# A change to a kernel

A Trainium2 kernel in Tile for eight cores. Each change is traced through the code before it is run; then its result is given, and at the end why.

## The inputs

From the reference program:

~~~python
kernel_name = 'mk_adaln_d1_jaxref_r8_272dc4'
~~~

The reference program's inputs, by name, type and shape, before any split over the cores:

~~~text
L0_attn_x: bfloat16 [8, 256, 256]
L0_attn_rms1_w: bfloat16 [256]
L0_attn_rms2_w: bfloat16 [256]
L0_attn_Wq: bfloat16 [256, 1536]
L0_attn_Wk: bfloat16 [256, 1536]
L0_attn_Wv: bfloat16 [256, 3072]
L0_attn_Wa: bfloat16 [256, 32]
L0_attn_Wb: bfloat16 [256, 32]
L0_attn_Wg: bfloat16 [256, 3072]
L0_attn_dt_bias: bfloat16 [32]
L0_attn_A_log: bfloat16 [32]
L0_attn_conv_q_w: bfloat16 [1536, 4]
L0_attn_conv_k_w: bfloat16 [1536, 4]
L0_attn_conv_v_w: bfloat16 [3072, 4]
L0_attn_gnorm_w: bfloat16 [96]
L0_attn_Wo: bfloat16 [3072, 256]
L0_attn_W1: bfloat16 [256, 704]
L0_attn_W3: bfloat16 [256, 704]
L0_attn_W2: bfloat16 [704, 256]
L0_ffn_gate_w: bfloat16 [256, 8]
L0_ffn_w1: bfloat16 [8, 256, 128]
L0_ffn_b1: bfloat16 [8, 128]
L0_ffn_w2: bfloat16 [8, 128, 256]
L0_ffn_b2: bfloat16 [8, 256]
L0_ffn_shared_w1: bfloat16 [256, 256]
L0_ffn_shared_b1: bfloat16 [256]
L0_ffn_shared_w2: bfloat16 [256, 256]
L0_ffn_shared_b2: bfloat16 [256]
L0_c: bfloat16 [8, 256]
L0_wmod: bfloat16 [256, 1536]
~~~

## The kernel

This version passes the check below. Parts that the changes do not touch are left out, as marked.

~~~python
from contextlib import ExitStack
from concourse import bass, mybir
F32 = mybir.dt.float32
BF = mybir.dt.bfloat16
I32 = mybir.dt.int32
AF = mybir.ActivationFunctionType
ALU = mybir.AluOpType
AX = mybir.AxisListType
# ... lines 9 to 15 stand in the diff
LN_EPS = 1e-5
def input_shard_spec():
    return {
        "L0_attn_x": (CORES, None, None),
        "L0_c": (CORES, None),
    }
def kernel(tc, ins, outs):
    nc = tc.nc
    out = outs[0][:, :, :]
    ins = {k: v[tuple(slice(None) for _ in v.shape)] for k, v in ins.items()}
    es = ExitStack()
    with es:
        const = es.enter_context(tc.tile_pool(name="const", bufs=1))
        work = es.enter_context(tc.tile_pool(name="work", bufs=2))
        grp = es.enter_context(tc.tile_pool(name="grp", bufs=1))
        rot = es.enter_context(tc.tile_pool(name="rot", bufs=3))
        psum = es.enter_context(tc.tile_pool(name="psum", bufs=2, space=bass.MemoryType.PSUM))
        _body(tc, nc, ins, out, const, work, grp, rot, psum)
def _body(tc, nc, ins, out, const, work, grp, rot, psum):
    NOSYNC = mybir.DependencyInfo(mybir.DependencyClass.NoSync, mybir.DependencyReason.DATA)
    V, S, G, PE = nc.vector, nc.scalar, nc.gpsimd, nc.tensor
    class Bank:
        def __init__(self, shape, dtype=F32, tag="d", bufs=4):
            self.t = psum.tile(shape, dtype, name="ps_" + tag, tag=tag, bufs=bufs)
            self.last = None
        def mm(self, o, lhsT, rhs, start=True, stop=True):
            i = PE.matmul(o, lhsT=lhsT, rhs=rhs, start=start, stop=stop, skip_group_check=True)
            self._chain(i)
        def tr(self, o, in_, ident):
            self._chain(PE.transpose(o, in_, ident))
        def _chain(self, i):
            if self.last is not None:
                tc.add_manual_dep(i.ins, self.last, NOSYNC, reason="bank order")
            self.last = i.ins.name
    def rsqrt(x, n, tag):
        y = work.tile([128, n], F32, name=tag + "y", tag=f"rsy{n}")
        t = work.tile([128, n], F32, name=tag + "t", tag=f"rst{n}")
        V.tensor_scalar(y[:].bitcast(I32), x.bitcast(I32), -0.5, 1597463007.0, ALU.mult, ALU.add)
        for it in range(3):
            V.tensor_tensor(t[:], x, y[:], ALU.mult)
            V.scalar_tensor_tensor(t[:], t[:], -0.5, y[:], ALU.mult, ALU.mult)
            V.scalar_tensor_tensor(x if it == 2 else y[:], t[:], 1.5, y[:], ALU.add, ALU.mult)
    def bc(ap, shape):
        return ap.to_broadcast(shape)
    xt = const.tile([128, 2, 256], BF, name="xt")
# ... lines 61 to 67 stand in the diff
    wab = const.tile([128, 2, 64], BF, name="wab")
    nc.sync.dma_start(out=wab[:, :, 0:32], in_=ins["L0_attn_Wa"].rearrange("(k p) n -> p k n", p=128))
    nc.sync.dma_start(out=wab[:, :, 32:64], in_=ins["L0_attn_Wb"].rearrange("(k p) n -> p k n", p=128))
    rms1 = const.tile([128, 2], BF, name="rms1")
    nc.sync.dma_start(out=rms1[:], in_=ins["L0_attn_rms1_w"].rearrange("(k p) -> p k", p=128))
    cwqk_in = const.tile([16, 2, 2, 192], BF, name="cwqk_in")
    nc.sync.dma_start(out=cwqk_in[:, 0], in_=ins["L0_attn_conv_k_w"].rearrange("(h r c) k -> h r (c k)", r=2, c=DK))
    nc.sync.dma_start(out=cwqk_in[:, 1], in_=ins["L0_attn_conv_q_w"].rearrange("(h r c) k -> h r (c k)", r=2, c=DK))
# ... lines 76 to 78 left out
    nc.sync.dma_start(out=dtb[:], in_=bc(ins["L0_attn_dt_bias"].unsqueeze(0), [128, 32]))
    alog = const.tile([128, 32], BF, name="alog")
    nc.sync.dma_start(out=alog[:], in_=bc(ins["L0_attn_A_log"].unsqueeze(0), [128, 32]))
# ... lines 82 to 85 left out
    def group_weights(g):
        wqk = grp.tile([128, 2, 2, 4, 2, 64], BF, name="wqk", bufs=2)
        st = grp.tile([128, 2, 2, 384], BF, name="wst", bufs=1)
        nc.sync.dma_start(out=st[:, 0], in_=wk_d[:, :, g * 384:(g + 1) * 384])
        nc.sync.dma_start(out=st[:, 1], in_=wq_d[:, :, g * 384:(g + 1) * 384])
        V.memset(wqk[:, :, :, :, :, 48:64], 0.0)
        for w in range(2):
            for k in range(2):
                V.tensor_copy(out=wqk[:, k, w, :, :, 0:48], in_=st[:, w, k].rearrange("p (h r c) -> p h r c", r=2, c=DK))
        wv = grp.tile([128, 2, 768], BF, name="wv", bufs=2)
        wg = grp.tile([128, 2, 768], BF, name="wg", bufs=2)
        nc.sync.dma_start(out=wv[:], in_=wv_d[:, :, g * 768:(g + 1) * 768])
        nc.sync.dma_start(out=wg[:], in_=wg_d[:, :, g * 768:(g + 1) * 768])
        return wqk, wv, wg
    gw = {0: group_weights(0), 1: group_weights(1)}
    wo = const.tile([128, 24, 256], BF, name="wo")
    wo_d = ins["L0_attn_Wo"].rearrange("(i p) n -> p i n", p=128)
    for i in range(2):
        nc.sync.dma_start(out=wo[:, i * 12:(i + 1) * 12], in_=wo_d[:, i * 12:(i + 1) * 12])
    gnw = const.tile([128, 3], BF, name="gnw")
    gn_d = ins["L0_attn_gnorm_w"].unsqueeze(1)
# ... lines 107 to 112 left out
    ident = const.tile([128, 128], BF, name="ident")
    G.affine_select(out=ident[:], in_=ones[:], pattern=[[1, 128]], compare_op=ALU.is_equal, fill=0.0, base=0, channel_multiplier=-1)
    triu = const.tile([128, 128], BF, name="triu")
    G.affine_select(out=triu[:], in_=ones[:], pattern=[[1, 128]], compare_op=ALU.is_ge, fill=0.0, base=0, channel_multiplier=-1)
    sfx = const.tile([128, 128], BF, name="sfx")
    G.affine_select(out=sfx[:], in_=ones[:], pattern=[[-1, 128]], compare_op=ALU.is_ge, fill=0.0, base=-1, channel_multiplier=1)
    blk1 = const.tile([128, 2], BF, name="blk1")
    V.memset(blk1[:], 0.0)
    V.memset(blk1[0:64, 0:1], 1.0)
    V.memset(blk1[64:128, 1:2], 1.0)
# ... lines 123 to 148 stand in the diff
    dL = [const.tile([128, 128], BF, name=f"dL{c}") for c in range(2)]
    dR = [const.tile([128, 32, 128], BF, name=f"dR{c}", tag=f"dR{c}") for c in range(2)]
    for c in range(2):
        S.copy(out=dR[c][0:96], in_=bc(dsel[:].unsqueeze(2), [96, 32, 128]))
        V.memset(dL[c][96:128], 1.0)
    cps = Bank([128, 2, 4, 16], BF)
    cwqk = const.tile([128, 16, 2, 4], BF, name="cwqk")
    V.memset(cwqk[:], 0.0)
    for w in range(2):
        for r in range(2):
            v = cwqk_in[:, w, r].rearrange("h (c k) -> h c k", k=4)
            for k in range(4):
                cps.tr(cps.t[r * 64:r * 64 + 48, w, k], v[:, :, k], ident[0:16, 0:16])
    for r in range(2):
        V.tensor_copy(out=cwqk[r * 64:r * 64 + 48], in_=cps.t[r * 64:r * 64 + 48].rearrange("p w k h -> p h w k"))
    cps = Bank([128, 4, 24], BF)
    cwv = const.tile([128, 24, 4], BF, name="cwv")
    v = cwv_in[:].rearrange("i (c k) -> i c k", k=4)
    for k in range(4):
        cps.tr(cps.t[:, k], v[:, :, k], ident[0:24, 0:24])
    V.tensor_copy(out=cwv[:], in_=cps.t[:].rearrange("p k i -> p i k"))
    cth = work.tile([128, 2], F32, name="cth")
    S.activation(cth[:], ct[:], AF.Tanh, scale=0.5)
    V.tensor_scalar(cth[:], cth[:], 0.5, 0.5, ALU.mult, ALU.add)
    cs = work.tile([128, 2], F32, name="cs")
    V.tensor_tensor(cs[:], cth[:], ct[:], ALU.mult)
    csb = const.tile([128, 2, 128], BF, name="csb")
    V.tensor_copy(out=csb[:], in_=bc(cs[:].unsqueeze(2), [128, 2, 128]))
    mod = const.tile([128, 6, 256], F32, name="mod")
    def mod_part(i):
        b = Bank([128, 512])
        for k in range(2):
            b.mm(b.t[:], csb[:, k], wmod[:, k, i * 512:(i + 1) * 512], start=k == 0, stop=k == 1)
        V.tensor_copy(out=mod[:, 2 * i:2 * i + 2], in_=b.t[:].rearrange("p (a d) -> p a d", a=2))
# ... lines 183 to 195 stand in the diff
        st = work.tile([128, 6], F32, name=tagp + "st")
        V.bn_stats(out=st[:], in_=src)
        mv = work.tile([128, 2], F32, name=tagp + "mv")
        V.bn_aggr(out=mv[:], in_=st[:])
        return mv
    def layernorm_mod(dst, src, scale_i, shift_i, tagp):
        mv = ln_stats(src, tagp)
        rs = work.tile([128, 1], F32, name=tagp + "rs")
        V.tensor_scalar(rs[:], mv[:, 1:2], LN_EPS, None, ALU.add)
        rsqrt(rs[:], 1, tagp)
        V.tensor_scalar(dst, src, mv[:, 0:1], rs[:], ALU.subtract, ALU.mult)
        V.tensor_tensor(dst, dst, mod[:, scale_i], ALU.mult)
        V.tensor_tensor(dst, dst, mod[:, shift_i], ALU.add)
    def rms_scale(src, tagp):
        mv = ln_stats(src, tagp)
        ms = work.tile([128, 1], F32, name=tagp + "ms")
        V.tensor_tensor(ms[:], mv[:, 0:1], mv[:, 0:1], ALU.mult)
        V.tensor_tensor(ms[:], ms[:], mv[:, 1:2], ALU.add)
        V.tensor_scalar(ms[:], ms[:], RMS_EPS, None, ALU.add)
        rsqrt(ms[:], 1, tagp)
        return ms
    def transposed(dst, src, wcol):
        for k in range(2):
            b = Bank([128, 256], BF)
            for c in range(2):
                b.tr(b.t[:, c * 128:(c + 1) * 128], src[:, c, k * 128:(k + 1) * 128], ident[:])
            if wcol is None:
                V.tensor_copy(out=dst[:, k], in_=b.t[:])
# ... lines 224 to 230 stand in the diff
        V.tensor_scalar(hr[:, c], h[:, c], ms[:], None, ALU.mult)
    hT = const.tile([128, 2, 256], BF, name="hT")
    rms1f = const.tile([128, 2], F32, name="rms1f")
    V.tensor_copy(out=rms1f[:], in_=rms1[:])
    rms2f = const.tile([128, 2], F32, name="rms2f")
    V.tensor_copy(out=rms2f[:], in_=rms2[:])
    transposed(hT, hr, rms1f)
    bab = Bank([128, 2, 64])
    for c in range(2):
        for k in range(2):
            bab.mm(bab.t[:, c], hT[:, k, c * 128:(c + 1) * 128], wab[:, k], start=k == 0, stop=k == 1)
    sp = work.tile([128, 2, 32], F32, name="sp")
    V.tensor_tensor(sp[:], bab.t[:, :, 0:32], bc(dtb[:].unsqueeze(1), [128, 2, 32]), ALU.add)
    beta = const.tile([128, 2, 32], F32, name="beta")
    S.activation(beta[:], bab.t[:, :, 32:64], AF.Tanh, scale=0.5)
    V.tensor_scalar(beta[:], beta[:], 0.5, 0.5, ALU.mult, ALU.add)
    S.activation(sp[:], sp[:], AF.Softplus)
    ea = work.tile([128, 32], F32, name="ea")
    S.activation(ea[:], alog[:], AF.Exp)
    gg = work.tile([128, 2, 32], F32, name="gg")
    V.tensor_tensor(gg[:], sp[:], bc(ea[:].unsqueeze(1), [128, 2, 32]), ALU.mult)
    V.tensor_scalar(gg[:], gg[:], -1.0, -88.0, ALU.mult, ALU.max)
    gp = const.tile([128, 2, 3, 32], BF, name="gp")
    gres = work.tile([128, 2, 32], F32, name="gres")
    V.tensor_copy(out=gp[:, :, 0], in_=gg[:])
    V.tensor_tensor(gres[:], gg[:], gp[:, :, 0], ALU.subtract)
    V.tensor_copy(out=gp[:, :, 1], in_=gres[:])
    V.tensor_tensor(gres[:], gres[:], gp[:, :, 1], ALU.subtract)
    V.tensor_copy(out=gp[:, :, 2], in_=gres[:])
    E = const.tile([128, 32, 2, 128], BF, name="E", tag="E")
    bcum = Bank([128, 2, 32])
    for i in range(3):
        bcum.mm(bcum.t[:, 0], sfx[:], gp[:, 0, i], start=i == 0, stop=i == 2)
    for i in range(3):
        bcum.mm(bcum.t[:, 1], triu[:], gp[:, 1, i], start=i == 0, stop=i == 2)
    ecum = const.tile([128, 2, 32], F32, name="ecum")
    S.activation(ecum[:], bcum.t[:], AF.Exp)
    for c in range(2):
        bG = Bank([96, 128])
        g3 = work.tile([128, 3, 3, 32], BF, name="g3")
        V.tensor_copy(out=g3[:], in_=bc(gp[:, c].unsqueeze(2), [128, 3, 3, 32]))
        for i in range(3):
            bG.mm(bG.t[:], g3[:, i].rearrange("p a h -> p (a h)"), triu[:], start=i == 0, stop=i == 2)
        par = work.tile([96, 128], BF, name="gpart", bufs=1)
        r1 = work.tile([96, 128], F32, name="gr1", bufs=1)
        V.tensor_copy(out=par[:], in_=bG.t[:])
        V.tensor_tensor(r1[:], bG.t[:], par[:], ALU.subtract)
        mid = work.tile([96, 128], BF, name="gmid", bufs=1)
        V.tensor_copy(out=mid[:], in_=r1[:])
        V.tensor_copy(out=par[32:64], in_=mid[32:64])
        V.tensor_tensor(r1[64:96], r1[64:96], mid[64:96], ALU.subtract)
        V.tensor_copy(out=par[64:96], in_=r1[64:96])
        V.tensor_scalar(dL[c][0:96], par[:], -1.0, None, ALU.mult)
        for i in range(3):
# ... lines 285 to 292 stand in the diff
                S.activation(E[:, h0:h0 + 4, c], b.t[:], AF.Exp)
    w13 = const.tile([128, 2, 2, INTER], BF, name="w13", tag="dR0")
    nc.sync.dma_start(out=w13[:, 0], in_=ins["L0_attn_W1"].rearrange("(k p) n -> p k n", p=128))
    nc.sync.dma_start(out=w13[:, 1], in_=ins["L0_attn_W3"].rearrange("(k p) n -> p k n", p=128))
    gwt = const.tile([128, 2, 8], BF, name="gwt")
# ... lines 298 to 310 left out
    nc.sync.dma_start(out=b2[:], in_=ins["L0_ffn_b2"][:, :])
    sb2 = const.tile([1, 256], BF, name="sb2")
    nc.sync.dma_start(out=sb2[:], in_=ins["L0_ffn_shared_b2"].unsqueeze(0))
    gnf = const.tile([128, 3], F32, name="gnf")
    V.tensor_copy(out=gnf[:], in_=gnw[:])
# ... lines 316 to 357 stand in the diff
            S.activation(kq[:, hl, 0:4].rearrange("p s t -> p (s t)"), cb.t[:].rearrange("p w t -> p (w t)"), AF.Silu)
            sq = rot.tile([128, 4, 128], BF, name="sq", bufs=2)
# ... lines 360 to 543 stand in the diff
        sl = work.tile([128, 256], BF, name="sl")
        S.activation(sl[0:n], b.t[0:n, 0], AF.Silu)
        V.tensor_tensor(hid[0:n, i], sl[0:n], b.t[0:n, 1], ALU.mult)
    b = Bank([128, 2, 256])
    for c in range(2):
        for i in range(6):
            n = 128 if i < 5 else 64
            b.mm(b.t[:, c], hid[0:n, i, c * 128:(c + 1) * 128], w2[0:n, i], start=i == 0, stop=i == 5)
    x1 = const.tile([128, 2, 256], F32, name="x1", tag="h")
    V.tensor_tensor(x1[:], oacc[:], b.t[:], ALU.add)
    V.tensor_tensor(x1[:], x1[:], bc(mod[:, 2].unsqueeze(1), [128, 2, 256]), ALU.mult)
    V.tensor_tensor(x1[:], x1[:], xt[:], ALU.add)
    h2 = work.tile([128, 2, 256], F32, name="h2", tag="h2", bufs=1)
    h2b = work.tile([128, 2, 256], BF, name="h2b", bufs=1)
    for c in range(2):
        layernorm_mod(h2[:, c], x1[:, c], 4, 3, "ln2")
    V.tensor_copy(out=h2b[:], in_=h2[:])
    h2T = const.tile([128, 2, 256], BF, name="h2T")
    transposed(h2T, h2b, None)
    bl = Bank([128, 2, 8])
    for c in range(2):
        for k in range(2):
            bl.mm(bl.t[:, c], h2T[:, k, c * 128:(c + 1) * 128], gwt[:, k], start=k == 0, stop=k == 1)
    lg = work.tile([128, 2, 8], F32, name="lg")
    V.tensor_copy(out=lg[:], in_=bl.t[:])
    gates = work.tile([128, 2, 8], BF, name="gates")
    for c in range(2):
        top = work.tile([128, 8], F32, name="top")
        V.max(out=top[:], in_=lg[:, c])
        th = work.tile([128, 1], F32, name="th")
        V.tensor_tensor(th[:], top[:, 0:1], top[:, 1:2], ALU.subtract)
        S.activation(th[:], th[:], AF.Tanh, scale=0.5)
        p2 = work.tile([128, 1], F32, name="p2")
        V.tensor_scalar(p2[:], th[:], -0.5, 0.5, ALU.mult, ALU.add)
        ga = work.tile([128, 8], F32, name="ga")
        V.tensor_scalar(ga[:], lg[:, c], top[:, 0:1], th[:], ALU.is_ge, ALU.mult)
        V.tensor_scalar(ga[:], ga[:], p2[:], None, ALU.add)
        V.scalar_tensor_tensor(gates[:, c], lg[:, c], top[:, 1:2], ga[:], ALU.is_ge, ALU.mult)
    bt = Bank([8, 2, 128], BF)
    for c in range(2):
        bt.tr(bt.t[:, c], gates[:, c], ident[:])
    gT = work.tile([8, 2, 128], BF, name="gT")
    V.tensor_copy(out=gT[:], in_=bt.t[:])
    bb1 = Bank([128, 10], BF)
# ... lines 588 to 596 stand in the diff
        for j in range(2):
            S.activation(he[:, e2 * 2 + j], b.t[:, j], AF.Gelu, bias=b1t[:, e2 * 2 + j:e2 * 2 + j + 1])
        if e2 < 4:
            bg = Bank([128, 2, 2, 128])
            for j in range(2):
                for c in range(2):
                    bg.mm(bg.t[:, j, c], bc(gates[:, c, e2 * 2 + j:e2 * 2 + j + 1], [128, 128]), ident[:])
            V.tensor_tensor(he[:, e2 * 2:e2 * 2 + 2], he[:, e2 * 2:e2 * 2 + 2], bg.t[:].rearrange("p j c t -> p j (c t)"), ALU.mult)
    b = Bank([128, 2, 256])
    for c in range(2):
        b.mm(b.t[:, c], gT[:, c], b2[:], start=True, stop=False)
        b.mm(b.t[:, c], ones[0:1, :], sb2[:], start=False, stop=False)
        for e in range(10):
            b.mm(b.t[:, c], he[:, e, c * 128:(c + 1) * 128], we2[:, e], start=False, stop=e == 9)
    res = work.tile([128, 2, 256], F32, name="res", tag="h2", bufs=1)
# ... lines 612 to 620 stand in the diff
~~~

## The check

Each version is built for the chip and then run in the instruction-level simulator with its race detector on. The run must end, and the outputs must be finite and agree with the reference within bounds. A version can fail by a data race, a semaphore race, a deadlock, NaN or inf, wrong values, a read of memory that it has not written, or a refusal by the build. The simulator fills memory that was never written with NaN and refuses most reads of bytes that still belong to an earlier tile. Tile gives a tile its slot at its first write; tiles of one tag take their slots in the order in which the code first writes them, while other ready work may be reordered; a deadlock over slots is found when the kernel is built.

## Change 1, to the kernel above

~~~diff
--- before.py
+++ after.py
@@ -9,7 +9,7 @@
 CORES = ("core_a", "core_b", "hbm")
 T, D = 256, 256
 H, DK, DV = 32, 48, 96
-NG, GH = 4, 8
+NG, GH = 8, 4
 INTER = 704
 RMS_EPS = 1e-5
 L2_EPS = 1e-6
@@ -61,7 +61,7 @@
     nc.sync.dma_start(out=xt[:], in_=ins["L0_attn_x"][0].rearrange("(a p) d -> p a d", p=128))
     ct = const.tile([128, 2], BF, name="ct")
     nc.sync.dma_start(out=ct[:], in_=ins["L0_c"][0].rearrange("(k p) -> p k", p=128))
-    wmod = grp.tile([128, 2, 1536], BF, name="wmod", tag="BP", bufs=2)
+    wmod = grp.tile([128, 2, 1536], BF, name="wmod", tag="wmod", bufs=1)
     wmod_d = ins["L0_wmod"].rearrange("(k p) n -> p k n", p=128)
     nc.sync.dma_start(out=wmod[:, :, 0:512], in_=wmod_d[:, :, 0:512])
     nc.sync.dma_start(out=wmod[:, :, 512:1536], in_=wmod_d[:, :, 512:1536])
@@ -123,26 +123,20 @@
     neg = const.tile([128, 4, 128], BF, name="neg")
     V.memset(neg[:], 0.0)
     G.affine_select(out=neg[:], in_=neg[:], pattern=[[0, 4], [1, 128]], compare_op=ALU.is_ge, fill=-30000.0, base=0, channel_multiplier=-1)
-    hsel = const.tile([8, 4, 128], BF, name="hsel")
+    hsel = const.tile([4, 2, 128], BF, name="hsel")
     V.memset(hsel[:], 1.0)
     G.affine_select(out=hsel[:].rearrange("p a (r c) -> p (a r) c", r=2), in_=hsel[:].rearrange("p a (r c) -> p (a r) c", r=2),
-                    pattern=[[1, 8], [0, 64]], compare_op=ALU.is_equal, fill=0.0, base=0, channel_multiplier=-1)
+                    pattern=[[1, 4], [0, 64]], compare_op=ALU.is_equal, fill=0.0, base=0, channel_multiplier=-1)
     wmask = const.tile([128, 7, 64], BF, name="wmask")
     V.memset(wmask[:], -1.0)
     for n in range(7):
         wm = wmask[:, n].rearrange("p (a b) -> p a b", b=1 << n)
         G.affine_select(out=wm, in_=wm, pattern=[[-(2 << n), 64 >> n], [0, 1 << n]], compare_op=ALU.is_ge, fill=0.0, base=-(1 << n), channel_multiplier=1)
         G.affine_select(out=wm, in_=wm, pattern=[[2 << n, 64 >> n], [0, 1 << n]], compare_op=ALU.is_ge, fill=0.0, base=(2 << n) - 1, channel_multiplier=-1)
-    pidx = const.tile([128, 7], I32, name="pidx")
-    G.iota(pidx[:], pattern=[[0, 7]], base=0, channel_multiplier=1)
-    pbit = const.tile([128, 7], I32, name="pbit")
-    for n in range(7):
-        V.tensor_scalar(pbit[:, n:n + 1], pidx[:, n:n + 1], n, 1, ALU.logical_shift_right, ALU.bitwise_and)
-    rmask = const.tile([128, 7], F32, name="rmask")
-    V.tensor_scalar(rmask[:], pbit[:], -1.0, 1.0, ALU.mult, ALU.add)
-    Wbuf = [const.tile([128, 16, 128], BF, name=f"Wn{i}") for i in range(2)]
+    Wbuf = [[const.tile([128, 8, 128], BF, name=f"Wn{i}_{n}") for n in range(7)] for i in range(2)]
     for i in range(2):
-        V.memset(Wbuf[i][:].bitcast(F32), 0.0)
+        for n in range(7):
+            G.memset(Wbuf[i][n][:].bitcast(F32), 0.0)
     dsel = const.tile([96, 32], BF, name="dsel")
     for i in range(3):
         G.affine_select(out=dsel[32 * i:32 * i + 32], in_=ones[32 * i:32 * i + 32, 0:32], pattern=[[1, 32]], compare_op=ALU.is_equal, fill=0.0, base=0, channel_multiplier=-1)
@@ -183,13 +177,13 @@
     def one_plus(i):
         V.tensor_scalar(mod[:, i], mod[:, i], 1.0, None, ALU.add)
     def clamp(i):
-        a = work.tile([128, 256], F32, name="clampa", bufs=1)
-        V.scalar_tensor_tensor(a[:], mod[:, i], -1.0, mod[:, i], ALU.mult, ALU.max)
-        V.tensor_scalar(a[:], a[:], 0.25, None, ALU.max)
-        s = work.tile([128, 256], F32, name="clamps", bufs=1)
-        V.tensor_scalar(s[:], mod[:, i], 0.0, 2.0, ALU.is_ge, ALU.mult)
-        V.tensor_scalar(s[:], s[:], -1.0, None, ALU.add)
-        V.tensor_tensor(mod[:, i], a[:], s[:], ALU.mult)
+        both = work.tile([128, 2, 256], F32, name="clamp", tag="h2", bufs=1)
+        a, s = both[:, 0], both[:, 1]
+        V.scalar_tensor_tensor(a, mod[:, i], -1.0, mod[:, i], ALU.mult, ALU.max)
+        V.tensor_scalar(a, a, 0.25, None, ALU.max)
+        V.tensor_scalar(s, mod[:, i], 0.0, 2.0, ALU.is_ge, ALU.mult)
+        V.tensor_scalar(s, s, -1.0, None, ALU.add)
+        V.tensor_tensor(mod[:, i], a, s, ALU.mult)
     mod_part(0)
     one_plus(1)
     def ln_stats(src, tagp):
@@ -224,7 +218,7 @@
             else:
                 V.tensor_scalar(dst[:, k], b.t[:], wcol[:, k:k + 1], None, ALU.mult)
     h = const.tile([128, 2, 256], F32, name="h", tag="h")
-    hr = work.tile([128, 2, 256], BF, name="hr", bufs=1)
+    hr = work.tile([128, 2, 256], BF, name="hr", tag="ff", bufs=1)
     for c in range(2):
         layernorm_mod(h[:, c], xt[:, c], 1, 0, "ln1")
         ms = rms_scale(h[:, c], "r1")
@@ -285,8 +279,7 @@
             nc.sync.dma_start(out=dR[c][96 + i:97 + i], in_=par[32 * i:32 * i + 32, :])
     for g in range(NG):
         for c in range(2):
-            for hf in range(2):
-                h0 = g * GH + hf * 4
+            for h0 in (g * GH,):
                 b = Bank([128, 4, 128])
                 b.mm(b.t[:], dL[c][0:99], dR[c][0:99, h0:h0 + 4], start=True, stop=False)
                 b.mm(b.t[:], ident[:], neg[:], start=False, stop=True)
@@ -316,42 +309,40 @@
     wov = wo[:].rearrange("p (a i) n -> p a i n", i=3)
     for i in range(3):
         V.tensor_scalar(wov[:, :, i], wov[:, :, i], gnf[:, i:i + 1], None, ALU.mult)
-    mod_part(1)
-    mod_part(2)
-    one_plus(4)
-    clamp(2)
-    clamp(5)
     NPB = 4
     pbuf = [const.tile([128, 2, 259], BF, name=f"pbuf{i}") for i in range(NPB)]
     for p in pbuf:
         V.memset(p[:, :, 0:3], 0.0)
     pcnt = [0]
-    def proj_pair(l0, l1):
-        b = Bank([128, 2, 256], tag="p", bufs=2)
-        for w, lh in ((0, l0), (1, l1)):
-            for k in range(2):
-                b.mm(b.t[:, w], lh(k), hT[:, k], start=k == 0, stop=k == 1)
-        p = pbuf[pcnt[0] % NPB]
-        if pcnt[0] % 2 == 0:
-            S.copy(out=p[:, :, 3:259], in_=b.t[:])
+    def next_p():
+        pcnt[0] += 1
+        return pbuf[pcnt[0] % NPB]
+    oacc = const.tile([128, 2, 256], F32, name="oacc")
+    st = [dict() for _ in range(NG)]
+    def conv(g):
+        me = st[g]
+        if g % 2 == 0:
+            me["w"] = gw.pop(g // 2)
+            if g // 2 + 2 < NG // 2:
+                gw[g // 2 + 2] = group_weights(g // 2 + 2)
         else:
-            V.tensor_copy(out=p[:, :, 3:259], in_=b.t[:])
-        pcnt[0] += 1
-        return p
-    oacc = const.tile([128, 2, 256], F32, name="oacc")
-    for g in range(NG):
-        wqk, wv, wg = gw.pop(g)
-        if g + 2 < NG:
-            gw[g + 2] = group_weights(g + 2)
-        kq = grp.tile([128, 4, 8, 128], BF, name="kq", tag="kq", bufs=2)
-        bss = Bank([128, 4, 4, 2])
-        for hl in range(4):
-            hp = g * 4 + hl
-            dg = rot.tile([128, 8, 128], BF, name="dgqk", tag="dgqk", bufs=3)
+            me["w"] = st[g - 1]["w"]
+        wqk, wv, wg = me["w"]
+        kq = me["kq"] = grp.tile([128, 2, 8, 128], BF, name="kq", tag="kq", bufs=3)
+        bss = Bank([128, 2, 4, 2], tag="s", bufs=1)
+        for hl in range(2):
+            hp = g * 2 + hl
+            wl = (g % 2) * 2 + hl
+            dg = rot.tile([128, 8, 128], BF, name="dgqk", tag="dgqk", bufs=2)
             G.affine_select(out=dg[:], in_=bc(cwqk[:, hp].rearrange("p w k -> p (w k)").unsqueeze(2), [128, 8, 128]),
                             pattern=[[0, 8], [1, 128]], compare_op=ALU.is_equal, fill=0.0, base=0, channel_multiplier=-1)
-            p = proj_pair(*[(lambda k, w=w, hl=hl, wqk=wqk: wqk[:, k, w, hl].rearrange("p r c -> p (r c)")) for w in range(2)])
-            cb = Bank([128, 2, 256], tag="c", bufs=2)
+            b = Bank([128, 2, 256], tag="pc", bufs=3)
+            for w in range(2):
+                for k in range(2):
+                    b.mm(b.t[:, w], wqk[:, k, w, wl].rearrange("p r c -> p (r c)"), hT[:, k], start=k == 0, stop=k == 1)
+            p = next_p()
+            S.copy(out=p[:, :, 3:259], in_=b.t[:])
+            cb = Bank([128, 2, 256], tag="pc", bufs=3)
             for w in range(2):
                 for k in range(4):
                     cb.mm(cb.t[:, w], dg[:, w * 4 + k], p[:, w, k:k + 256], start=k == 0, stop=k == 3)
@@ -360,184 +351,231 @@
             G.tensor_tensor(sq[:], kq[:, hl, 0:4], kq[:, hl, 0:4], ALU.mult)
             for s in range(4):
                 bss.mm(bss.t[:, hl, s], sq[:, s], blk1[:])
+            yield
+        vt = me["vt"] = grp.tile([128, 2, 384], BF, name="vt", bufs=3)
+        gt = me["gt"] = grp.tile([128, 2, 384], BF, name="gt", bufs=3)
+        o0 = (g % 2) * 384
+        ps, dvs = [], []
+        for j in range(3):
+            dv = rot.tile([128, 4, 128], BF, name="dgv", tag="dgv", bufs=4)
+            G.affine_select(out=dv[:], in_=bc(cwv[:, g * 3 + j].unsqueeze(2), [128, 4, 128]),
+                            pattern=[[0, 4], [1, 128]], compare_op=ALU.is_equal, fill=0.0, base=0, channel_multiplier=-1)
+            dvs.append(dv)
+        for js in ((0, 1), (2,)):
+            b = Bank([128, 2, 256], tag="pc", bufs=3)
+            for w, j in enumerate(js):
+                for k in range(2):
+                    b.mm(b.t[:, w], wv[:, k, o0 + j * 128:o0 + (j + 1) * 128], hT[:, k], start=k == 0, stop=k == 1)
+            p = next_p()
+            S.copy(out=p[:, 0:len(js), 3:259], in_=b.t[:, 0:len(js)])
+            ps += [p[:, w] for w in range(len(js))]
+        yield
         hs = slice(g * GH, (g + 1) * GH)
-        rk = grp.tile([128, 2, 4, 2], F32, name="rk", bufs=2)
+        rk = grp.tile([128, 2, 2, 2], F32, name="rk", bufs=2)
         V.tensor_scalar(rk[:], bss.t[:, :, 0:2].rearrange("p h c r -> p c h r"), L2_EPS, None, ALU.add)
-        rsqrt(rk[:].rearrange("p c h r -> p (c h r)"), 16, "rk")
+        epsq = me["epsq"] = grp.tile([128, 2, 4], F32, name="epsq", bufs=3)
+        V.tensor_scalar(epsq[:].rearrange("p c (h r) -> p c h r", r=2), bss.t[:, :, 2:4].rearrange("p h c r -> p c h r"),
+                        L2_EPS, float(DK) * RMS_EPS, ALU.add, ALU.mult)
+        rsqrt(rk[:].rearrange("p c h r -> p (c h r)"), 8, "rk")
         rkf = rk[:].rearrange("p c h r -> p c (h r)")
-        brk = grp.tile([128, 2, 8], F32, name="brk", bufs=2)
+        brk = grp.tile([128, 2, 4], F32, name="brk", bufs=2)
         V.tensor_tensor(brk[:], beta[:, :, hs], rkf, ALU.mult)
-        st2 = grp.tile([128, 4, 8], BF, name="st2", bufs=2)
+        st2 = grp.tile([128, 4, 4], BF, name="st2", bufs=2)
         V.tensor_tensor(st2[:, 0:2], brk[:], rkf, ALU.mult)
         V.tensor_tensor(st2[:, 2], st2[:, 1], ecum[:, 1, hs], ALU.mult)
         V.tensor_copy(out=st2[:, 3], in_=ecum[:, 1, hs])
-        epsq = grp.tile([128, 2, 8], F32, name="epsq", bufs=2)
-        V.tensor_scalar(epsq[:].rearrange("p c (h r) -> p c h r", r=2), bss.t[:, :, 2:4].rearrange("p h c r -> p c h r"),
-                        L2_EPS, float(DK) * RMS_EPS, ALU.add, ALU.mult)
-        bst = Bank([8, 4, 128], BF)
+        for c in range(2):
+            cb = Bank([128, 384], tag="pc", bufs=3)
+            for j in range(3):
+                for k in range(4):
+                    cb.mm(cb.t[:, j * 128:(j + 1) * 128], ps[j][:, c * 128 + k:c * 128 + k + 128], dvs[j][:, k], start=k == 0, stop=k == 3)
+            S.activation(vt[:, c], cb.t[:], AF.Silu)
+            vv = vt[:, c].rearrange("p (h v) -> p h v", v=DV)
+            G.tensor_tensor(vv, vv, bc(brk[:, c].unsqueeze(2), [128, 4, DV]), ALU.mult)
+            yield
+        bst = Bank([4, 4, 128], BF, tag="s", bufs=1)
         for s in range(4):
             bst.tr(bst.t[:, s], st2[:, s], ident[:])
-        st2T = grp.tile([8, 4, 128], BF, name="st2T", bufs=2)
+        st2T = grp.tile([4, 4, 128], BF, name="st2T", bufs=2)
         V.tensor_copy(out=st2T[:], in_=bst.t[:])
-        for hl in range(4):
-            b = Bank([128, 4, 128])
+        for hl in range(2):
+            b = Bank([128, 4, 128], tag="pc", bufs=3)
             b.mm(b.t[:], hsel[:, hl], st2T[:])
             V.tensor_tensor(kq[:, hl, 4:6], kq[:, hl, 0:2], b.t[:, 0:2], ALU.mult)
             V.tensor_tensor(kq[:, hl, 6:8], kq[:, hl, 1:4:2], b.t[:, 2:4], ALU.mult)
-        vt = grp.tile([128, 2, 768], BF, name="vt", bufs=2)
-        gt = grp.tile([128, 2, 768], BF, name="gt", bufs=2)
-        for hf in range(2):
-            cbs = [Bank([128, 384], tag="c", bufs=2) for _ in range(2)]
-            i0 = g * 6 + hf * 3
-            for j in range(3):
-                i = i0 + j
-                dv = rot.tile([128, 4, 128], BF, name="dgv", tag="dgv", bufs=3)
-                G.affine_select(out=dv[:], in_=bc(cwv[:, i].unsqueeze(2), [128, 4, 128]),
-                                pattern=[[0, 4], [1, 128]], compare_op=ALU.is_equal, fill=0.0, base=0, channel_multiplier=-1)
-                b = Bank([128, 256], tag="p", bufs=2)
-                for k in range(2):
-                    b.mm(b.t[:], wv[:, k, (hf * 3 + j) * 128:(hf * 3 + j + 1) * 128], hT[:, k], start=k == 0, stop=k == 1)
-                p = pbuf[pcnt[0] % NPB]
-                if pcnt[0] % 2 == 0:
-                    S.copy(out=p[:, 0, 3:259], in_=b.t[:])
-                else:
-                    V.tensor_copy(out=p[:, 0, 3:259], in_=b.t[:])
-                pcnt[0] += 1
-                for c in range(2):
-                    for k in range(4):
-                        cbs[c].mm(cbs[c].t[:, j * 128:(j + 1) * 128], p[:, 0, c * 128 + k:c * 128 + k + 128], dv[:, k], start=k == 0, stop=k == 3)
-            for c in range(2):
-                S.activation(vt[:, c, hf * 384:(hf + 1) * 384], cbs[c].t[:], AF.Silu)
-            for c in range(2):
-                b = Bank([128, 384], tag="p", bufs=2)
-                for k in range(2):
-                    b.mm(b.t[:], hT[:, k, c * 128:(c + 1) * 128], wg[:, k, hf * 384:(hf + 1) * 384], start=k == 0, stop=k == 1)
-                S.activation(gt[:, c, hf * 384:(hf + 1) * 384], b.t[:], AF.Silu)
+            yield
         for c in range(2):
-            vv = vt[:, c].rearrange("p (h v) -> p h v", v=DV)
-            G.tensor_tensor(vv, vv, bc(brk[:, c].unsqueeze(2), [128, 8, DV]), ALU.mult)
+            b = Bank([128, 384], tag="pc", bufs=3)
+            for k in range(2):
+                b.mm(b.t[:], hT[:, k, c * 128:(c + 1) * 128], wg[:, k, o0:o0 + 384], start=k == 0, stop=k == 1)
+            S.activation(gt[:, c], b.t[:], AF.Silu)
+        yield
+    def delta(g):
+        me = st[g]
+        kq, vt, gt, epsq = me["kq"], me["vt"], me["gt"], me["epsq"]
+        hs = slice(g * GH, (g + 1) * GH)
+        X = grp.tile([128, 8, 128], BF, name="X", bufs=2)
+        Y = grp.tile([128, 8, 128], BF, name="Y", bufs=2)
+        idv = ident[:].rearrange("p (a w) -> p a w", w=2)
+        id0, id1 = (bc(idv[:, :, w].unsqueeze(1), [128, 8, 64]) for w in range(2))
+        G.tensor_copy(out=X[:, :, 1::2], in_=id1)
+        G.tensor_copy(out=Y[:, :, 0::2], in_=id0)
         BP = grp.tile([128, GH, 2, 2, 128], BF, name="BP", tag="BP", bufs=2)
-        for hl in range(4):
+        for hl in range(2):
             for r in range(2):
                 b = Bank([128, 2, 2, 128])
                 for c in range(2):
                     b.mm(b.t[:, c], kq[r * 64:(r + 1) * 64, hl, c], kq[r * 64:(r + 1) * 64, hl, 2 + c:6:2])
                 hh = 2 * hl + r
                 V.tensor_tensor(BP[:, hh], b.t[:], bc(E[:, g * GH + hh].unsqueeze(2), [128, 2, 2, 128]), ALU.mult)
-        X = grp.tile([128, 16, 128], BF, name="X", bufs=2)
-        Y = grp.tile([128, 16, 128], BF, name="Y", bufs=2)
-        G.tensor_copy(out=X[:], in_=bc(ident[:].unsqueeze(1), [128, 16, 128]))
-        G.tensor_copy(out=Y[:], in_=bc(ident[:].unsqueeze(1), [128, 16, 128]))
+            yield
         for n in range(7):
             bsz = 1 << n
             nb = 64 // bsz
-            Wn = Wbuf[n % 2]
-            def half(t, q, which):
+            Wn = Wbuf[g % 2][n]
+            def half(t, which, q=slice(None)):
                 return t.rearrange("p q (a w b) -> p q a w b", w=2, b=bsz)[:, q, :, which]
-            for q8 in range(2):
-                qs = slice(q8 * 8, q8 * 8 + 8)
-                b = Bank([128, 8, 64])
+            def flat(t, q=slice(None)):
+                return t[:, q].rearrange("p q (a b) -> p q a b", b=bsz)
+            b = Bank([128, 8, 64])
+            for q in range(8):
+                rhs = idv[:, :, 0].unsqueeze(2) if n == 0 else half(X[:], 0, q)
+                b.mm(b.t[:, q].rearrange("p (a b) -> p a b", b=bsz), BP[:, q // 2, q % 2, 1], rhs)
+            if n < 5:
+                V.tensor_tensor(half(Wn[:], 0), flat(b.t[:]), bc(wmask[:, n].rearrange("p (a b) -> p a b", b=bsz).unsqueeze(1), [128, 8, nb, bsz]), ALU.mult)
+            else:
+                for a in range(nb):
+                    rows = slice((2 * a + 1) * bsz, (2 * a + 2) * bsz)
+                    S.activation(half(Wn[:], 0)[rows, :, a], flat(b.t[:])[rows, :, a], AF.Copy, scale=-1.0)
+            bx = None
+            if n == 0:
+                V.tensor_tensor(X[:, :, 0::2], Wn[:, :, 0::2], id0, ALU.add)
+            elif n < 6:
+                bx = Bank([128, 8, 64])
+                bx.mm(flat(bx.t[:]), ident[:], half(X[:], 0), start=True, stop=False)
                 for q in range(8):
-                    qq = q8 * 8 + q
-                    rhs = ident[:].rearrange("p (a w b) -> p a w b", w=2, b=bsz)[:, :, 0] if n == 0 else half(X[:], qq, 0)
-                    b.mm(b.t[:, q].rearrange("p (a b) -> p a b", b=bsz), BP[:, qq // 2, qq % 2, 1], rhs)
-                bv = b.t[:].rearrange("p q (a b) -> p q a b", b=bsz)
-                V.tensor_tensor(half(Wn[:], qs, 0), bv, bc(wmask[:, n].rearrange("p (a b) -> p a b", b=bsz).unsqueeze(1), [128, 8, nb, bsz]), ALU.mult)
-                bx = None
-                if n == 0:
-                    V.tensor_tensor(half(X[:], qs, 0), half(X[:], qs, 0), half(Wn[:], qs, 0), ALU.add)
-                elif n < 6:
-                    bx = Bank([128, 8, 64])
-                    for q in range(8):
-                        qq = q8 * 8 + q
-                        bx.mm(bx.t[:, q].rearrange("p (a b) -> p a b", b=bsz), Y[:, qq], half(Wn[:], qq, 0))
-                by = Bank([128, 8, 64])
-                for q in range(8):
-                    qq = q8 * 8 + q
-                    rhs = ident[:].rearrange("p (a w b) -> p a w b", w=2, b=bsz)[:, :, 1] if n == 0 else half(Y[:], qq, 1)
-                    by.mm(by.t[:, q].rearrange("p (a b) -> p a b", b=bsz), Wn[:, qq], rhs)
-                if bx is not None:
-                    V.tensor_tensor(half(X[:], qs, 0), half(X[:], qs, 0), bx.t[:].rearrange("p q (a b) -> p q a b", b=bsz), ALU.add)
-                V.scalar_tensor_tensor(half(Y[:], qs, 1), by.t[:].rearrange("p q (a b) -> p q a b", b=bsz), rmask[:, n:n + 1], half(Y[:], qs, 1), ALU.mult, ALU.add)
-        dl = grp.tile([128, 2, 8, DV], BF, name="dl", bufs=1)
-        for hf in range(2):
+                    bx.mm(bx.t[:, q].rearrange("p (a b) -> p a b", b=bsz), Y[:, q], half(Wn[:], 0, q), start=False, stop=True)
+            by = Bank([128, 8, 64])
+            by.mm(flat(by.t[:]), ident[:], id1.unsqueeze(3) if n == 0 else half(Y[:], 1), start=True, stop=False)
+            for q in range(8):
+                rhs = idv[:, :, 1].unsqueeze(2) if n == 0 else half(Y[:], 1, q)
+                by.mm(by.t[:, q].rearrange("p (a b) -> p a b", b=bsz), Wn[:, q], rhs, start=False, stop=True)
+            if bx is not None:
+                S.copy(out=half(X[:], 0), in_=flat(bx.t[:]))
+            if n % 2 == 0:
+                V.tensor_copy(out=half(Y[:], 1), in_=flat(by.t[:]))
+            else:
+                S.copy(out=half(Y[:], 1), in_=flat(by.t[:]))
+            yield
+        dl = grp.tile([128, 2, 4, DV], BF, name="dl", bufs=2)
+        b = Bank([128, 4, DV])
+        for q in range(4):
+            b.mm(b.t[:, q], Y[:, q * 2], vt[:, 0, q * DV:(q + 1) * DV])
+        S.copy(out=dl[:, 0], in_=b.t[:])
+        bk = Bank([128, 2, 128], BF)
+        for hl in range(2):
+            bk.tr(bk.t[:, hl], kq[:, hl, 0], ident[:])
+        kt = grp.tile([128, 4, 64], BF, name="kt", bufs=2)
+        V.tensor_tensor(kt[:], bk.t[:].rearrange("p h (r c) -> p (h r) c", c=64), bc(ecum[:, 0, hs].unsqueeze(2), [128, 4, 64]), ALU.mult)
+        S1 = grp.tile([128, 2, 2, DV], BF, name="S1", bufs=2)
+        G.memset(S1[:].bitcast(F32), 0.0)
+        yield
+        b = Bank([128, 2, 2 * DV])
+        for hl in range(2):
+            b.mm(b.t[:, hl], kt[:, 2 * hl:2 * hl + 2].rearrange("p r c -> p (r c)"), dl[:, 0, 2 * hl:2 * hl + 2].rearrange("p r v -> p (r v)"))
+        V.tensor_copy(out=S1[0:64, :, 0], in_=b.t[0:64, :, 0:DV])
+        S.copy(out=S1[64:128, :, 1], in_=b.t[64:128, :, DV:2 * DV])
+        yield
+        rhs1 = grp.tile([128, 384], BF, name="rhs1", bufs=2)
+        b = Bank([128, 2, 2 * DV])
+        for hl in range(2):
+            b.mm(b.t[:, hl], kq[:, hl, 6], S1[:, hl].rearrange("p r v -> p (r v)"))
+        V.tensor_tensor(rhs1[:], vt[:, 1], b.t[:].rearrange("p q v -> p (q v)"), ALU.subtract)
+        yield
+        b = Bank([128, 4, DV])
+        for q in range(4):
+            b.mm(b.t[:, q], Y[:, q * 2 + 1], rhs1[:, q * DV:(q + 1) * DV])
+        S.copy(out=dl[:, 1], in_=b.t[:])
+        yield
+        og = grp.tile([128, 2, 384], BF, name="og", bufs=2)
+        oss = work.tile([128, 2, 4], F32, name="oss")
+        for c in range(2):
             b = Bank([128, 4, DV])
             for q in range(4):
-                hh = hf * 4 + q
-                b.mm(b.t[:, q], Y[:, hh * 2], vt[:, 0, hh * DV:(hh + 1) * DV])
-            V.tensor_copy(out=dl[:, 0, hf * 4:hf * 4 + 4], in_=b.t[:])
-        bk = Bank([128, 4, 128], BF)
-        for hl in range(4):
-            bk.tr(bk.t[:, hl], kq[:, hl, 0], ident[:])
-        kt = grp.tile([128, 8, 64], BF, name="kt", bufs=1)
-        V.tensor_tensor(kt[:], bk.t[:].rearrange("p h (r c) -> p (h r) c", c=64), bc(ecum[:, 0, hs].unsqueeze(2), [128, 8, 64]), ALU.mult)
-        S1 = grp.tile([128, 4, 2, DV], BF, name="S1", bufs=1)
-        G.memset(S1[:], 0.0)
-        for hf in range(2):
-            b = Bank([128, 2, 2 * DV])
-            for q in range(2):
-                hl = hf * 2 + q
-                b.mm(b.t[:, q], kt[:, 2 * hl:2 * hl + 2].rearrange("p r c -> p (r c)"), dl[:, 0, 2 * hl:2 * hl + 2].rearrange("p r v -> p (r v)"))
-            for r in range(2):
-                V.tensor_copy(out=S1[r * 64:(r + 1) * 64, hf * 2:hf * 2 + 2, r], in_=b.t[r * 64:(r + 1) * 64, :, r * DV:(r + 1) * DV])
-        rhs1 = grp.tile([128, 768], BF, name="rhs1", bufs=1)
-        for hf in range(2):
-            b = Bank([128, 2, 2 * DV])
-            for q in range(2):
-                hl = hf * 2 + q
-                b.mm(b.t[:, q], kq[:, hl, 6], S1[:, hl].rearrange("p r v -> p (r v)"))
-            V.tensor_tensor(rhs1[:, hf * 384:(hf + 1) * 384], vt[:, 1, hf * 384:(hf + 1) * 384], b.t[:].rearrange("p q v -> p (q v)"), ALU.subtract)
-        for hf in range(2):
-            b = Bank([128, 4, DV])
-            for q in range(4):
-                hh = hf * 4 + q
-                b.mm(b.t[:, q], Y[:, hh * 2 + 1], rhs1[:, hh * DV:(hh + 1) * DV])
-            V.tensor_copy(out=dl[:, 1, hf * 4:hf * 4 + 4], in_=b.t[:])
-        og = grp.tile([128, 2, 768], BF, name="og", bufs=1)
+                if c == 1 and q % 2 == 0:
+                    b.mm(b.t[:, q:q + 2], kq[:, q // 2, 7], S1[:, q // 2], start=True, stop=False)
+                b.mm(b.t[:, q], BP[:, q, c, 0], dl[:, c, q], start=c == 0, stop=True)
+            osq = work.tile([128, 4, DV], BF, name="osq")
+            S.activation(osq[:], b.t[:], AF.Square)
+            V.tensor_reduce(oss[:, c], osq[:], AX.X, ALU.add)
+            V.tensor_tensor(og[:, c], b.t[:].rearrange("p q v -> p (q v)"), gt[:, c], ALU.mult)
+        yield
+        V.scalar_tensor_tensor(oss[:], oss[:], 1.0 / DV, epsq[:], ALU.mult, ALU.add)
+        rsqrt(oss[:].rearrange("p c h -> p (c h)"), 8, "o")
         for c in range(2):
-            oss = work.tile([128, 8], F32, name="oss")
             ogv = og[:, c].rearrange("p (h v) -> p h v", v=DV)
-            for hf in range(2):
-                hv = slice(hf * 4, hf * 4 + 4)
-                b = Bank([128, 4, DV])
-                for q in range(4):
-                    hh = hf * 4 + q
-                    if c == 1 and q % 2 == 0:
-                        hl = hh // 2
-                        b.mm(b.t[:, q:q + 2], kq[:, hl, 7], S1[:, hl], start=True, stop=False)
-                    b.mm(b.t[:, q], BP[:, hh, c, 0], dl[:, c, hh], start=c == 0, stop=True)
-                osq = work.tile([128, 4, DV], BF, name="osq")
-                S.activation(osq[:], b.t[:], AF.Square)
-                V.tensor_reduce(oss[:, hv], osq[:], AX.X, ALU.add)
-                V.tensor_tensor(ogv[:, hv], b.t[:], gt[:, c].rearrange("p (h v) -> p h v", v=DV)[:, hv], ALU.mult)
-            V.scalar_tensor_tensor(oss[:], oss[:], 1.0 / DV, epsq[:, c], ALU.mult, ALU.add)
-            rsqrt(oss[:], 8, "o")
-            G.tensor_tensor(ogv, ogv, bc(oss[:].unsqueeze(2), [128, 8, DV]), ALU.mult)
-        ogT = grp.tile([128, 6, 2, 128], BF, name="ogT", bufs=1)
-        for i3 in range(2):
-            b = Bank([128, 3, 2, 128], BF)
-            for i in range(3):
-                for c in range(2):
-                    b.tr(b.t[:, i, c], og[:, c, (i3 * 3 + i) * 128:(i3 * 3 + i + 1) * 128], ident[:])
-            S.copy(out=ogT[:, i3 * 3:i3 * 3 + 3], in_=b.t[:])
-        b = Bank([128, 2, 256])
-        for c in range(2):
-            for i in range(6):
-                b.mm(b.t[:, c], ogT[:, i, c], wo[:, g * 6 + i], start=i == 0, stop=i == 5)
-        V.tensor_tensor(oacc[:], (h if g == 0 else oacc)[:], b.t[:], ALU.add)
-    we2 = grp.tile([128, 10, 256], BF, name="we2", tag="BP", bufs=2)
+            G.tensor_tensor(ogv, ogv, bc(oss[:, c].unsqueeze(2), [128, 4, DV]), ALU.mult)
+        yield
+        b = Bank([128, 3, 2, 128], BF)
+        for i in range(3):
+            for c in range(2):
+                b.tr(b.t[:, i, c], og[:, c, i * 128:(i + 1) * 128], ident[:])
+        ogT = me["ogT"] = grp.tile([128, 3, 2, 128], BF, name="ogT", bufs=3)
+        S.copy(out=ogT[:], in_=b.t[:])
+        yield
+        if g % 2 == 1:
+            b = Bank([128, 2, 256])
+            for c in range(2):
+                for i in range(6):
+                    b.mm(b.t[:, c], st[g - 1 + i // 3]["ogT"][:, i % 3, c], wo[:, (g - 1) * 3 + i], start=i == 0, stop=i == 5)
+            V.tensor_tensor(oacc[:], (h if g == 1 else oacc)[:], b.t[:], ALU.add)
+        yield
+    def late_mod():
+        mod_part(1)
+        yield
+        mod_part(2)
+        yield
+        one_plus(4)
+        clamp(2)
+        clamp(5)
+        yield
+    for _ in conv(0):
+        pass
+    cur = {}
+    extra = late_mod()
+    for k in range(NG + 1):
+        if k < NG:
+            cur[k] = delta(k)
+        cv = conv(k + 1) if k + 1 < NG else None
+        for i in range(9):
+            if k - 1 in cur:
+                next(cur[k - 1], None)
+            if k in cur:
+                next(cur[k], None)
+            if cv is not None:
+                next(cv, None)
+            if k == 2:
+                next(extra, None)
+        for x in (cv, cur.get(k - 1)):
+            if x is not None:
+                for _ in x:
+                    pass
+    we2 = grp.tile([128, 10, 256], BF, name="we2", tag="wmod", bufs=1)
     nc.sync.dma_start(out=we2[:, 0:8], in_=ins["L0_ffn_w2"].rearrange("e p n -> p e n"))
     nc.sync.dma_start(out=we2[:, 8:10], in_=ins["L0_ffn_shared_w2"].rearrange("(e p) n -> p e n", p=128))
-    ff = work.tile([128, 2, 256], BF, name="ff", bufs=1)
+    ff = work.tile([128, 2, 256], BF, name="ff", tag="ff", bufs=1)
     for c in range(2):
         ms = rms_scale(oacc[:, c], "r2")
         V.tensor_scalar(ff[:, c], oacc[:, c], ms[:], None, ALU.mult)
     ffT = const.tile([128, 2, 256], BF, name="ffT")
     transposed(ffT, ff, rms2f)
-    hid = grp.tile([128, 6, 256], BF, name="hid", tag="kq", bufs=2)
+    tail = const.tile([128, 8192], BF, name="tail", tag="E")
+    hid = tail[:, 6656:8192].rearrange("p (i t) -> p i t", i=6)
+    he = tail[:, 4096:6656].rearrange("p (e t) -> p e t", e=10)
+    every = tail[:, 0:4096].rearrange("p (r f) -> p r f", r=8)
     for i in range(6):
         n = 128 if i < 5 else 64
-        b = Bank([128, 2, 256], tag="c", bufs=2)
+        b = Bank([128, 2, 256], tag="pc", bufs=3)
         for w in range(2):
             for k in range(2):
                 b.mm(b.t[0:n, w], w13[:, w, k, i * 128:i * 128 + n], ffT[:, k], start=k == 0, stop=k == 1)
@@ -588,9 +626,8 @@
     bb1.tr(bb1.t[:], b1in[:], ident[0:10, 0:10])
     b1t = const.tile([128, 10], F32, name="b1t")
     V.tensor_copy(out=b1t[:], in_=bb1.t[:])
-    he = grp.tile([128, 10, 256], BF, name="he", tag="kq", bufs=2)
     for e2 in range(5):
-        b = Bank([128, 2, 256], tag="c", bufs=2)
+        b = Bank([128, 2, 256], tag="pc", bufs=3)
         for j in range(2):
             for k in range(2):
                 b.mm(b.t[:, j], we1[:, k, e2 * 2 + j], h2T[:, k], start=k == 0, stop=k == 1)
@@ -612,9 +649,8 @@
     V.tensor_tensor(res[:], b.t[:], bc(mod[:, 5].unsqueeze(1), [128, 2, 256]), ALU.mult)
     mine = const.tile([128, 512], BF, name="mine")
     V.tensor_tensor(mine[:].rearrange("p (c d) -> p c d", c=2), res[:], x1[:], ALU.add)
-    every = const.tile([128, 8, 512], BF, name="every", tag="E")
-    with tc.collective(replica_groups=[list(range(8))], shared_outs=[every[:]], sems=1) as cc:
+    with tc.collective(replica_groups=[list(range(8))], shared_outs=[every], sems=1) as cc:
         (recv,) = cc.sems
-        cc.remote_dma_broadcast_einops(every[:], mine[:], remote_sem=recv, repeat="R p f -> S p R f")
-        cc.wait_inc(recv, 16, acquire=[every[:]])
-    nc.sync.dma_start(out=out.rearrange("r (c p) d -> p r c d", p=128), in_=every[:].rearrange("p r (c d) -> p r c d", c=2))
+        cc.remote_dma_broadcast_einops(every, mine[:], remote_sem=recv, repeat="R p f -> S p R f")
+        cc.wait_inc(recv, 16, acquire=[every])
+    nc.sync.dma_start(out=out.rearrange("r (c p) d -> p r c d", p=128), in_=every.rearrange("p r (c d) -> p r c d", c=2))
~~~

### Trace

1. Hunks in order.
- NG, GH go from 4, 8 to 8, 4: same 32 heads, smaller groups.
- `wmod` leaves tag "BP" for its own tag, bufs=1.
- `hsel` becomes [4,2,128]. `rmask`, `pbit` and `pidx` go. `Wbuf` becomes 2 x 7 tiles of [128,8,128], zeroed by GpSimd.
- `clamp` uses one tile under tag "h2"; `hr` shares tag "ff".
- The E loop does one block of 4 heads per g.
- The group body splits into generators `conv` and `delta`, interleaved; PSUM tags become "d" 4, "pc" 3, "s" 1; `late_mod` runs at k == 2.
- `we2` takes tag "wmod"; `hid`, `he`, `every` become slices of `tail` under tag "E".
- The collective takes the slice `every`.

2. PSUM count. Tags "d" 4, "pc" 3 and "s" 1 make 8 banks, the whole of PSUM. The largest tiles, [128,4,128] and [128,8,64] F32, are 2048 B, one bank each. It fits.

3. SBUF, as a difference from the passing version.
- const: Wbuf 8192 to 28672 (+20480), hsel -512, three index tiles about -84. E and tail are both 16384.
- grp: BP 16384 to 8192 plus wmod 6144 (-2048); kq 16384 to 12288 (-4096); vt and gt 6144 to 4608 each (-3072); X and Y 16384 to 8192 in all (-8192); ogT 3072 to 4608 (+1536); dl, kt, S1, rhs1, og halve in size and double in bufs; the small ones about -224.
- rot: dgqk -2048, dgv +1024. work: clamp tiles -2048, hr -1024, 16-wide rsqrt tiles -256.
- Net is about -560 B. No growth, so no refusal for space.

4. Generator trips. `delta` yields 2 + 7 + 8 = 17 times; `conv` yields 2+1+2+2+1 = 8.
- k=0: conv(0) already drained; delta(0) advances 9 (BP twice, then n=0..6); conv(1) completes.
- k=1: delta(0) takes its remaining 8, delta(1) takes 9, conv(2) completes.
- k=8: only delta(7) remains; `k in cur` is false and cv is None. Every group finishes.

5. Do three live groups fit the slots? In trip k, kq, vt, gt and epsq of k-1, k, k+1 are live, and bufs=3. The drain loop at the end of k finishes delta(k-1) before conv(k+2) writes. X, Y, BP have at most two live groups with bufs=2. ogT(g-1) and ogT(g) meet at odd g, with bufs=3. `oss` belongs to the late half only, so one delta holds it. No cycle here.

6. Banks held over yields: only `bss`, tag "s". Its last reads (`rk`, `epsq`) stand before `bst`, also "s", is written; the next conv's `bss` follows `st2T`. In `delta`, b, bx, by are all consumed before the yield. Their consumers need no later "d" slot. No deadlock from four slots.

7. Weights. conv(0) calls group_weights(2), whose wqk waits for slot 0, read by conv(0) and conv(1). Neither reads group 2, so they proceed; conv(2) similarly asks for group 3, waiting on conv(2), conv(3). wst(3) needs wst(2), released once conv(1) frees wqk(0). Acyclic. Indices: `wl = (g % 2) * 2 + hl` covers 0..3, `hp` reaches 15, `cwv` index g*3+j reaches 23, wo index (g-1)*3+i reaches 23.

8. pbuf. One conv takes four `next_p` calls, exactly NPB. The two V buffers kept in `ps` are not rewritten before conv(g+1). dvs holds 3 of 4 dgv slots. The padding columns 0:3 are never touched.

9. Is dropping `rmask` right? It zeroed rows of `by` whose partition has bit n set. Those rows come from columns of lhsT Wn in half 1. Formerly Wn was shared between levels, so half 1 held old data. Now each (parity, n) has its own tile, `G.memset(Wbuf[i][n]...)` clears it, and only half 0 is ever written, so those rows add zero.

10. n >= 5 skips wmask and writes `S.activation(half(Wn[:], 0)[rows, :, a], ..., scale=-1.0)`. For n=5 rows are 32:64 with a=0 and 96:128 with a=1; for n=6, 64:128. wmask is -1 exactly for p in [2a·bsz+bsz, 2a·bsz+2bsz). The other rows stay zero from the memset. Start partitions are 32, 96 and 64. ScalarE computes func(scale·in), so the sign is right.

11. Are X and Y read unwritten? X odd columns get id1, even columns get `Wn + id0` at n=0. Y even columns get id0; odd ones come from `by` at n=0, which reads `idv` and `Wn`, not Y. First full reads are at n=1, after both. All bytes are written.

12. Accumulation. `bx.mm(flat(bx.t[:]), ident[:], half(X[:], 0), start=True, stop=False)` covers all 512 columns and sets their bits; the eight per-q matmuls with start=False add. The Trainium skill's PSUM page says a first_mm clears the bank's bits and later writes add where set; `_chain` keeps that order. The copies then replace X and Y with old plus product, the former sum. In `og`, c=1 issues a start at q=2 after columns 0:2 are finished, so clearing their bits loses nothing.

13. Reordered small work. epsq is read from bss before "s" is reused; the [128,2,4] layouts of epsq and oss agree as c then (h r). hsel with pattern [[1,4],[0,64]] gives row 2·hl+r, matching the four rows of st2T. S1 writes come from V on partitions 0:64 and S on 64:128, different quadrants, and Tile orders them within a bank anyway.

14. late_mod. mod_part(1), mod_part(2), then the clamps run on three trips at k == 2; `mod[:, 2]` is first read at x1. wmod's readers end there, so we2 can take its slot. The clamp tile under "h2" is released before h2 is written. The two tiles of "ff", hr and ff, are far apart.

15. tail. every 0:4096, he 4096:6656 (10·256), hid 6656:8192 (6·256): disjoint and exact. Could a peer write `every` while this core still reads E? The tile takes E's slot at hid's first write, and E's release covers the last BP multiply in delta(7). Peers' data depends on `shared_outs=[every]`, an access of tail, so it is behind the same slot. The shape handed over, [128,8,512], is unchanged; only the row pitch grows. How the collective treats a slice is in no printed line; nothing printed forbids it.

16. Weighing: no fault survived. The riskiest new access is the remote write into `every`, a slice of tail; `cc.wait_inc(recv, 16, acquire=[every])` and the slot handover from E close it. Next is the loss of rmask, closed by the per-level zeroed Wbuf. The forecast is a pass.

Verdict before the run: it passes the check (chance of passing: 80 in 100).

### Result

The version passed the check.

## Why change 1 passed

A near version was refused by the build:

~~~text
ValueError: Not enough space for pool "grp" with 97.78125 kb per partition, max_allocated=0 in MemoryType.SB. There was 90.5 kb per partition left
Pool allocated at kernel.py:30
~~~

From that version to this one (the hunks that bear on the fault; one other is left out):

~~~diff
--- before.py
+++ after.py
@@ -178,11 +178,11 @@
         V.tensor_scalar(mod[:, i], mod[:, i], 1.0, None, ALU.add)
     def clamp(i):
-        a = work.tile([128, 256], F32, name="clampa", bufs=1)
-        V.scalar_tensor_tensor(a[:], mod[:, i], -1.0, mod[:, i], ALU.mult, ALU.max)
-        V.tensor_scalar(a[:], a[:], 0.25, None, ALU.max)
-        s = work.tile([128, 256], F32, name="clamps", bufs=1)
-        V.tensor_scalar(s[:], mod[:, i], 0.0, 2.0, ALU.is_ge, ALU.mult)
-        V.tensor_scalar(s[:], s[:], -1.0, None, ALU.add)
-        V.tensor_tensor(mod[:, i], a[:], s[:], ALU.mult)
+        both = work.tile([128, 2, 256], F32, name="clamp", tag="h2", bufs=1)
+        a, s = both[:, 0], both[:, 1]
+        V.scalar_tensor_tensor(a, mod[:, i], -1.0, mod[:, i], ALU.mult, ALU.max)
+        V.tensor_scalar(a, a, 0.25, None, ALU.max)
+        V.tensor_scalar(s, mod[:, i], 0.0, 2.0, ALU.is_ge, ALU.mult)
+        V.tensor_scalar(s, s, -1.0, None, ALU.add)
+        V.tensor_tensor(mod[:, i], a, s, ALU.mult)
     mod_part(0)
     one_plus(1)
@@ -219,5 +219,5 @@
                 V.tensor_scalar(dst[:, k], b.t[:], wcol[:, k:k + 1], None, ALU.mult)
     h = const.tile([128, 2, 256], F32, name="h", tag="h")
-    hr = work.tile([128, 2, 256], BF, name="hr", bufs=1)
+    hr = work.tile([128, 2, 256], BF, name="hr", tag="ff", bufs=1)
     for c in range(2):
         layernorm_mod(h[:, c], xt[:, c], 1, 0, "ln1")
@@ -334,5 +334,5 @@
             hp = g * 2 + hl
             wl = (g % 2) * 2 + hl
-            dg = rot.tile([128, 8, 128], BF, name="dgqk", tag="dgqk", bufs=3)
+            dg = rot.tile([128, 8, 128], BF, name="dgqk", tag="dgqk", bufs=2)
             G.affine_select(out=dg[:], in_=bc(cwqk[:, hp].rearrange("p w k -> p (w k)").unsqueeze(2), [128, 8, 128]),
                             pattern=[[0, 8], [1, 128]], compare_op=ALU.is_equal, fill=0.0, base=0, channel_multiplier=-1)
@@ -561,8 +561,8 @@
                 for _ in x:
                     pass
-    we2 = grp.tile([128, 10, 256], BF, name="we2", tag="we2", bufs=1)
+    we2 = grp.tile([128, 10, 256], BF, name="we2", tag="wmod", bufs=1)
     nc.sync.dma_start(out=we2[:, 0:8], in_=ins["L0_ffn_w2"].rearrange("e p n -> p e n"))
     nc.sync.dma_start(out=we2[:, 8:10], in_=ins["L0_ffn_shared_w2"].rearrange("(e p) n -> p e n", p=128))
-    ff = work.tile([128, 2, 256], BF, name="ff", bufs=1)
+    ff = work.tile([128, 2, 256], BF, name="ff", tag="ff", bufs=1)
     for c in range(2):
         ms = rms_scale(oacc[:, c], "r2")
@@ -570,5 +570,8 @@
     ffT = const.tile([128, 2, 256], BF, name="ffT")
     transposed(ffT, ff, rms2f)
-    hid = grp.tile([128, 6, 256], BF, name="hid", tag="late", bufs=2)
+    tail = const.tile([128, 8192], BF, name="tail", tag="E")
+    hid = tail[:, 6656:8192].rearrange("p (i t) -> p i t", i=6)
+    he = tail[:, 4096:6656].rearrange("p (e t) -> p e t", e=10)
+    every = tail[:, 0:4096].rearrange("p (r f) -> p r f", r=8)
     for i in range(6):
         n = 128 if i < 5 else 64
@@ -624,5 +627,4 @@
     b1t = const.tile([128, 10], F32, name="b1t")
     V.tensor_copy(out=b1t[:], in_=bb1.t[:])
-    he = grp.tile([128, 10, 256], BF, name="he", tag="late", bufs=2)
     for e2 in range(5):
         b = Bank([128, 2, 256], tag="pc", bufs=3)
~~~

The tightest place was SBUF space. Deciding rule, from the message: each pool must fit in what is left per partition.

In the near version `we2` had its own tag (5120 B) and `hid`/`he` shared tag "late" with bufs=2 (2 x 5120 B). This version's grp tiles, added from the printed lines, come to 84768 B, 82.78125 KiB. Adding 5120 + 10240 = 15360 B gives 100128 B, exactly the refused 97.78125 kb against 90.5, an excess of 7.28125 KiB.

Here `tag="wmod"` lets `we2` reuse 6144 B whose last reader is `late_mod`, and `hid` and `he` become slices of `tail`, which takes the existing 16384 B of tag "E". Grp falls by 15 KiB.

The other edits free 5 KiB: the clamp tile under "h2" 2048 B, `hr` under "ff" 1024 B, `dgqk` bufs=2 2048 B. These were likely needed too. If pools are placed in the order written and no rot tile is left out, 90.5 + 3 - 82.78 leaves 10.72 KiB for rot, which needs 10; each edit alone exceeds the 0.72 spare (not run). Reuse stays sound because the new owners' first writes follow the old readers.

The trace in hindsight. Step 3 decided it: recounted, with the index tiles padded to 32 B each, const +19872, grp -16096, rot -1024 and work -3328 give -576 B, close to "about -560 B", so space that sufficed before suffices again. Steps 14 and 15 close the reuse of "wmod", "h2", "ff" and "E", which is what made that sum possible. Steps 9 to 12 close the dropped `rmask` and the PSUM accumulation. Step 15's "Peers' data depends on" the slice being handled like a whole tile rested on unseen behaviour of the collective; the pass settles that the build and simulator accept it, and the count of 16 fits eight pushes of 2 each. Nothing about the chip is settled by the run.

To carry over. When a change enlarges constant buffers and pays for it by merging tags, add each pool in bytes per partition, taking the largest tile times bufs per tag, then check that each shared tag's old readers end before the new owner's first write.
